# Layer norm tail fused into one Vector instruction; index-slot refill of the GINE edge pass moved from the Vector engine to the Scalar engine

A Trainium2 kernel in raw Bass, reviewed for correctness before it was run.

## The reference

~~~python
import numpy as np
import jax
import jax.numpy as jnp
def _softmax(x, axis=-1):
    return jax.nn.softmax(x, axis=axis)
def _gelu(x):
    return jax.nn.gelu(x, approximate=True)
def _silu(x):
    return jax.nn.silu(x)
def _sigmoid(x):
    return jax.nn.sigmoid(x)
def _layernorm(x, axis=-1, eps=1e-05):
    m = jnp.mean(x, axis=axis, keepdims=True)
    v = jnp.var(x, axis=axis, keepdims=True)
    return (x - m) / jnp.sqrt(v + eps)
def _scatter_add(tgt, idx, src, axis=0):
    return tgt.at[idx].add(src)
def _segment_sum(src, seg, n):
    return jax.ops.segment_sum(src, seg, n)
kernel_name = 'mk_gnn_preln_d2_gnn_r32_71ac7e'
def setup_inputs(seed: int=0):
    np.random.seed(seed)
    _w = jnp.asarray
    def _rec_inputs():
        import jax
        import jax.numpy as jnp
        _gk = jax.random.key(seed)
        x = -0.000202 + 1 * jax.random.normal(jax.random.fold_in(_gk, 1), (3125, 128), jnp.float32)
        _s = jax.random.randint(jax.random.fold_in(_gk, 2), (25000,), 0, 3125, jnp.int32)
        _d = jax.random.randint(jax.random.fold_in(_gk, 3), (25000,), 0, 3125, jnp.int32)
        _loop = jnp.arange(3125, dtype=jnp.int32)
        src = jnp.concatenate([_s, _d, _loop])
        dst = jnp.concatenate([_d, _s, _loop])
        _o = jnp.argsort(dst, stable=True)
        src = src[_o]
        dst = dst[_o]
        edge_attr_128 = 5.93493e-05 + 1.00006 * jax.random.normal(jax.random.fold_in(_gk, 11), (53125, 128), jnp.float32)
        return (x, src, dst, edge_attr_128)
    x, src, dst, edge_attr_128 = _rec_inputs()
    def _L0_gnn_setup():
        import jax, jax.numpy as jnp
        import numpy as np
        N_NODES = 50000
        def sage_conv(x, src, dst, Wl, bl, Wr, n_nodes):
            msg = x[src]
            summed = jax.ops.segment_sum(msg, dst, num_segments=n_nodes)
            ones = jnp.ones((src.shape[0], 1), dtype=x.dtype)
            cnt = jax.ops.segment_sum(ones, dst, num_segments=n_nodes)
            agg = summed / jnp.maximum(cnt, 1.0)
            return agg @ Wl.T + bl + x @ Wr.T
        key = jax.random.key(seed)
        ks = jax.random.split(key, 12)
        d = 128
        E = 25000
        x = jax.random.normal(ks[0], (N_NODES, d), dtype=jnp.float32)
        edge_index = jax.random.randint(ks[1], (2, E), 0, N_NODES, dtype=jnp.int64)
        s = 0.05
        mk = lambda k: jax.random.normal(k, (d, d), dtype=jnp.float32) * s
        return {'x': x, 'edge_index': edge_index, 'W1l': mk(ks[2]), 'b1': jnp.zeros((d,), jnp.float32), 'W1r': mk(ks[3]), 'W2l': mk(ks[4]), 'b2': jnp.zeros((d,), jnp.float32), 'W2r': mk(ks[5]), 'W3l': mk(ks[6]), 'b3': jnp.zeros((d,), jnp.float32), 'W3r': mk(ks[7])}
    _L0_gnn_all = _L0_gnn_setup()
    _L0_gnn_in = {k: v for k, v in _L0_gnn_all.items() if k in ('W1l', 'b1', 'W1r', 'W2l', 'b2', 'W2r', 'W3l', 'b3', 'W3r')}
    del _L0_gnn_all
    def _L1_gnn_setup():
        import jax, jax.numpy as jnp
        import numpy as np
        N = 50000
        E = 18750
        D = 128
        def _mlp(x, W1, b1, W2, b2):
            h = jax.nn.gelu(x @ W1 + b1, approximate=False)
            return h @ W2 + b2
        key = jax.random.key(seed)
        ks = jax.random.split(key, 12)
        s = 1.0 / np.sqrt(D)
        inp = {'x': jax.random.normal(ks[0], (N, D), dtype=jnp.float32), 'edge_index': jax.random.randint(ks[1], (2, E), 0, N, dtype=jnp.int64), 'edge_attr': jax.random.normal(ks[2], (E, D), dtype=jnp.float32), 'We1': jax.random.uniform(ks[3], (D, D), jnp.float32, -s, s), 'be1': jax.random.uniform(ks[4], (D,), jnp.float32, -s, s), 'We2': jax.random.uniform(ks[5], (D, D), jnp.float32, -s, s), 'be2': jax.random.uniform(ks[6], (D,), jnp.float32, -s, s), 'Wu1': jax.random.uniform(ks[7], (D, D), jnp.float32, -s, s), 'bu1': jax.random.uniform(ks[8], (D,), jnp.float32, -s, s), 'Wu2': jax.random.uniform(ks[9], (D, D), jnp.float32, -s, s), 'bu2': jax.random.uniform(ks[10], (D,), jnp.float32, -s, s), 'eps': jnp.zeros((1,), dtype=jnp.float32)}
        return inp
    _L1_gnn_all = _L1_gnn_setup()
    _L1_gnn_in = {k: v for k, v in _L1_gnn_all.items() if k in ('We1', 'be1', 'We2', 'be2', 'Wu1', 'bu1', 'Wu2', 'bu2', 'eps')}
    del _L1_gnn_all
    return {'x': x, 'src': src, 'dst': dst, 'edge_attr_128': edge_attr_128, 'L0_gnn_W1l': _L0_gnn_in['W1l'], 'L0_gnn_b1': _L0_gnn_in['b1'], 'L0_gnn_W1r': _L0_gnn_in['W1r'], 'L0_gnn_W2l': _L0_gnn_in['W2l'], 'L0_gnn_b2': _L0_gnn_in['b2'], 'L0_gnn_W2r': _L0_gnn_in['W2r'], 'L0_gnn_W3l': _L0_gnn_in['W3l'], 'L0_gnn_b3': _L0_gnn_in['b3'], 'L0_gnn_W3r': _L0_gnn_in['W3r'], 'L1_gnn_We1': _L1_gnn_in['We1'], 'L1_gnn_be1': _L1_gnn_in['be1'], 'L1_gnn_We2': _L1_gnn_in['We2'], 'L1_gnn_be2': _L1_gnn_in['be2'], 'L1_gnn_Wu1': _L1_gnn_in['Wu1'], 'L1_gnn_bu1': _L1_gnn_in['bu1'], 'L1_gnn_Wu2': _L1_gnn_in['Wu2'], 'L1_gnn_bu2': _L1_gnn_in['bu2'], 'L1_gnn_eps': _L1_gnn_in['eps']}
def reference(x, src, dst, edge_attr_128, L0_gnn_W1l, L0_gnn_b1, L0_gnn_W1r, L0_gnn_W2l, L0_gnn_b2, L0_gnn_W2r, L0_gnn_W3l, L0_gnn_b3, L0_gnn_W3r, L1_gnn_We1, L1_gnn_be1, L1_gnn_We2, L1_gnn_be2, L1_gnn_Wu1, L1_gnn_bu1, L1_gnn_Wu2, L1_gnn_bu2, L1_gnn_eps):
    import jax
    import jax.numpy as jnp
    def _L0_gnn_ref(x, edge_index, W1l, b1, W1r, W2l, b2, W2r, W3l, b3, W3r):
        import jax, jax.numpy as jnp
        import numpy as np
        N_NODES = 50000
        def sage_conv(x, src, dst, Wl, bl, Wr, n_nodes):
            msg = x[src]
            summed = jax.ops.segment_sum(msg, dst, num_segments=n_nodes)
            ones = jnp.ones((src.shape[0], 1), dtype=x.dtype)
            cnt = jax.ops.segment_sum(ones, dst, num_segments=n_nodes)
            agg = summed / jnp.maximum(cnt, 1.0)
            return agg @ Wl.T + bl + x @ Wr.T
        src, dst = (edge_index[0], edge_index[1])
        n = x.shape[0]
        h = jax.nn.relu(sage_conv(x, src, dst, W1l, b1, W1r, n))
        h = jax.nn.relu(sage_conv(h, src, dst, W2l, b2, W2r, n))
        return sage_conv(h, src, dst, W3l, b3, W3r, n)
    def _L1_gnn_ref(x, edge_index, edge_attr, We1, be1, We2, be2, Wu1, bu1, Wu2, bu2, eps):
        import jax, jax.numpy as jnp
        import numpy as np
        N = 50000
        E = 18750
        D = 128
        def _mlp(x, W1, b1, W2, b2):
            h = jax.nn.gelu(x @ W1 + b1, approximate=False)
            return h @ W2 + b2
        src, dst = (edge_index[0], edge_index[1])
        messages = _mlp(x[src] + edge_attr, We1, be1, We2, be2)
        aggregated = jax.ops.segment_sum(messages, dst, num_segments=x.shape[0])
        return _mlp((1.0 + eps) * x + aggregated, Wu1, bu1, Wu2, bu2)
    edge_index = jnp.stack([src, dst])
    h = jnp.maximum(_layernorm(x, axis=-1), 0.0)
    x = x + _L0_gnn_ref(h, edge_index, L0_gnn_W1l, L0_gnn_b1, L0_gnn_W1r, L0_gnn_W2l, L0_gnn_b2, L0_gnn_W2r, L0_gnn_W3l, L0_gnn_b3, L0_gnn_W3r)
    h = jnp.maximum(_layernorm(x, axis=-1), 0.0)
    x = x + _L1_gnn_ref(h, edge_index, edge_attr_128, L1_gnn_We1, L1_gnn_be1, L1_gnn_We2, L1_gnn_be2, L1_gnn_Wu1, L1_gnn_bu1, L1_gnn_Wu2, L1_gnn_bu2, L1_gnn_eps)
    return x
_drawn_inputs = setup_inputs
def setup_inputs(seed=0):
    import zlib
    import numpy as np
    out = dict(_drawn_inputs(seed))
    spreads = {'L0_gnn_b1': (0.0, 0.371), 'L0_gnn_b2': (0.0, 0.1), 'L0_gnn_b3': (0.0, 0.1)}
    factors = {'L1_gnn_bu1': 2.963}
    for name, (base, spread) in spreads.items():
        noise = np.random.default_rng([zlib.crc32(name.encode()), seed]).standard_normal(out[name].shape)
        drawn = base * np.exp(spread * noise) if base else spread * noise
        out[name] = jnp.asarray(drawn.astype(out[name].dtype))
    for name, factor in factors.items():
        out[name] = (out[name] * factor).astype(out[name].dtype)
    return out
~~~

## The kernel before

This version passed the check below.

Parts that the change does not touch are left out, as marked.

~~~python
from contextlib import ExitStack
import numpy as np
import concourse.bass as bass
from concourse import mybir
ALU = mybir.AluOpType
ACT = mybir.ActivationFunctionType
AX = mybir.AxisListType
F32 = mybir.dt.float32
BF16 = mybir.dt.bfloat16
I32 = mybir.dt.int32
F16 = mybir.dt.float16
P = 128
D = 128
BANK = 512
EPS_LN = 1e-5
class Shapes:
    def __init__(self, n_nodes, n_edges):
        self.N, self.E = n_nodes, n_edges
        self.NP = 125
        self.NB = n_nodes // self.NP
        self.EP = 125
        self.TG = 5
# ... lines 23 to 31 left out
RING = 10
SB_RING = 5
PS_RING = 2
def semaphores(nc, ctx, prefix=""):
    taken = []
    def sem(name):
        taken.append(nc.alloc_semaphore(prefix + name))
# ... lines 39 to 46 left out
def gnn_kernel(nc, t, out):
    s = Shapes(t["x"].shape[0], t["src"].shape[0])
    table = nc.dram_tensor("table", (s.N, D), F32, kind="Internal").ap()
    counts = nc.dram_tensor("counts", (s.NB, s.N), F16, kind="Internal").ap()
    lists = {n: nc.dram_tensor("list_" + n, (P, s.NT + RING), dt, kind="Internal").ap()
             for n, dt in (("src_idx", I32), ("dst_abs", F32), ("dst_rel", F32))}
    engines = (nc.sync, nc.gpsimd, nc.scalar, nc.vector, nc.tensor)
    with ExitStack() as ctx:
        k = {}
        def tensors(ctx, **shapes):
            for name, (shape, dt) in shapes.items():
                again = "_2" if name in k else ""
                k[name] = ctx.enter_context(nc.sbuf_tensor(name + again, shape, dt))
        k["ps"] = ctx.enter_context(nc.psum_tensor("ps", [P, 8 * BANK], F32))
# ... lines 61 to 64 left out
        with ExitStack() as first:
            tensors(first, x=([P, s.NB * D], F32), iota=([P, BANK], F32), iota16=([P, BANK], F16),
                    zeros=([P, BANK], BF16), src_idx=([P, s.NT + RING], I32), dst_abs=([P, s.NT], F32),
                    dst_rel=([P, s.NT], F32))
            prepare(nc, s, t, k)
            save_lists(nc, s, k, lists)
            layer_norm(nc, s, k, "ln0")
        with ExitStack() as dense:
# ... lines 73 to 88 left out
            with nc.Else():
# ... lines 90 to 92 left out
                dense_layers(nc, s, k)
        tensors(ctx, src_idx=([P, s.NT + RING], I32), dst_abs=([P, s.NT], F32), dst_rel=([P, s.NT], F32),
                iota=([P, BANK], F32), zeros=([P, BANK], BF16), cnt1=([1, s.N], F32), hT=([P, s.N], F32),
                aT=([P, s.N + s.W], F32), rcntT=([P, s.N], F32), x=([P, s.NB * D], F32),
# ... lines 97 to 99 left out
        load_second(nc, s, t, k, lists)
        def edges(kind, name):
            for first in range(0, s.CH, 4):
                n = min(4, s.CH - first)
                zero_sums(nc, s, k, n)
                edge_pass(nc, s, t, k, table, kind, (first, n), f"{name}g{first}")
                take_sums(nc, s, k, first, n)
        with nc.If(spill):
            for e in engines:
                e.nop()
            edges("count", "cnt")
            take_counts(nc, s, k)
            turn_rows(nc, s, k, table, None, "turn0")
            for layer in (1, 2, 3):
                edges("sage", f"sage{layer}")
                sage_nodes(nc, s, k, table, layer)
        with nc.Else():
# ... lines 117 to 126 left out
        with nc.Else():
            for e in engines:
                e.nop()
            edge_pass(nc, s, t, k, table, "gine", None, "ginew")
        gine_nodes(nc, s, k, out)
def prepare(nc, s, t, k):
    with ExitStack() as ctx:
        def sb(name, shape, dt=F32):
            return ctx.enter_context(nc.sbuf_tensor(name, shape, dt))
# ... lines 136 to 147 left out
        G, T = s.NG, s.TG
# ... lines 149 to 172 left out
        def _(dve):
            n = [0]
            def step(ins):
                n[0] += 1
                ins.then_inc(ev, 1)
                dve.wait_ge(ev, n[0])
            step(dve.memset(k["src_idx"][:, :], 0))
            dve.wait_ge(edges_in, 32)
            step(dve.tensor_copy(srcf[0:G, :], ed["src"][0:G, :]))
            step(dve.tensor_copy(dstf[0:G, :], ed["dst"][0:G, :]))
            step(dve.tensor_reduce(col[0:G, 0:1], dstf[0:G, :], AX.X, ALU.min))
            step(dve.tensor_reduce(col[0:G, 1:2], dstf[0:G, :], AX.X, ALU.max))
            step(dve.tensor_scalar(relf[0:G, :], dstf[0:G, :], col[0:G, 0:1], None, ALU.subtract))
            step(dve.tensor_scalar(col[0:G, 3:4], col[0:G, 1:2], col[0:G, 0:1], float(s.W), ALU.subtract, ALU.is_ge))
            dve.wait_ge(turned, 1)
            for i, (dst, m) in enumerate((("src_idx", 0), ("dst_abs", 1), ("dst_rel", 2))):
                step(dve.tensor_copy(k[dst][0:s.EP, 0:s.NT].rearrange("p (g j) -> p j g", j=T),
                                     k["ps"][0:s.EP, m * BANK:m * BANK + T * G].rearrange("p (j g) -> p j g", j=T)))
            step(dve.tensor_copy(k["starts"][0:1, :], k["ps"][0:1, 3 * BANK:3 * BANK + G]))
            step(dve.tensor_reduce(viol[0:1, :], k["ps"][0:1, 3 * BANK + G:3 * BANK + 2 * G], AX.X, ALU.max))
            step(dve.tensor_copy(k["spill"][0:1, :], viol[0:1, :]))
            dve.wait_ge(made, 1)
            step(dve.tensor_copy(k["iota"][:, :], iota_i[:, :]))
            step(dve.tensor_copy(k["iota16"][:, :], iota_i[:, :]))
            dve.wait_ge(turned, 2)
            for i, w in enumerate(raw):
                step(dve.tensor_copy(k[w][:, :], k["ps"][:, 4 * BANK + i * D:4 * BANK + (i + 1) * D]))
            step(dve.tensor_scalar(k["eps1"][:, :], k["ps"][:, 6 * BANK:6 * BANK + 1], 1.0, None, ALU.add))
        @block.tensor
        def _(pe):
            pe.wait_ge(made, 4)
            pe.wait_ge(ev, 7)
            for m, a in enumerate((srcf, dstf, relf)):
                for j in range(T):
                    pe.transpose(k["ps"][0:s.EP, m * BANK + j * G:m * BANK + (j + 1) * G],
                                 a[0:G, j:s.EP * T:T], k["ident"][0:G, 0:G])
            pe.transpose(k["ps"][0:1, 3 * BANK:3 * BANK + G], col[0:G, 0:1], k["ident"][0:G, 0:G])
            pe.transpose(k["ps"][0:1, 3 * BANK + G:3 * BANK + 2 * G], col[0:G, 3:4],
                         k["ident"][0:G, 0:G]).then_inc(turned, 1)
            pe.wait_ge(loaded, 16 * 6)
            for i, w in enumerate(raw):
                pe.transpose(k["ps"][:, 4 * BANK + i * D:4 * BANK + (i + 1) * D], raw[w][:, :], k["ident"][:, :])
            pe.wait_ge(small, 16 * 4)
            pe.matmul(k["ps"][:, 6 * BANK:6 * BANK + 1], k["ones"][0:1, :], epst[0:1, 0:1],
                      start=True, stop=True).then_inc(turned, 1)
def layer_norm(nc, s, k, name):
    with ExitStack() as ctx:
        st = ctx.enter_context(nc.sbuf_tensor(name + "_st", [P, 4, s.NB], F32))
        sq = ctx.enter_context(nc.sbuf_tensor(name + "_sq", [P, s.NB, D], F32))
        sem = semaphores(nc, ctx, name)
        dn, rt = sem("_dn"), sem("_rt")
        block = ctx.enter_context(nc.Block())
        x = k["x"][0:s.NP, :].rearrange("p (b d) -> p b d", d=D)
        h = k["hn"][0:s.NP, :].rearrange("p (b d) -> p b d", d=D)
        q = sq[0:s.NP, :, :]
        def bc(i):
            return st[0:s.NP, i, :].rearrange("p (b a) -> p b a", a=1).to_broadcast([s.NP, s.NB, D])
        @block.vector
        def _(dve):
            n = [0]
            def step(ins):
                n[0] += 1
                ins.then_inc(dn, 1)
                dve.wait_ge(dn, n[0])
            step(dve.tensor_reduce(st[0:s.NP, 0, :], x, AX.X, ALU.add))
            step(dve.tensor_scalar(st[0:s.NP, 1, :], st[0:s.NP, 0, :], 1.0 / D, None, ALU.mult))
            step(dve.tensor_tensor(h, x, bc(1), ALU.subtract))
            step(dve.tensor_tensor(q, h, h, ALU.mult))
            step(dve.tensor_reduce(st[0:s.NP, 2, :], q, AX.X, ALU.add))
            step(dve.tensor_scalar(st[0:s.NP, 3, :], st[0:s.NP, 2, :], 1.0 / D, EPS_LN, ALU.mult, ALU.add))
            dve.wait_ge(rt, 1)
            step(dve.reciprocal(st[0:s.NP, 1, :], st[0:s.NP, 0, :]))
            step(dve.tensor_tensor(q, h, bc(1), ALU.mult))
            step(dve.tensor_scalar(h, q, 0.0, None, ALU.max))
        @block.scalar
        def _(act):
            act.wait_ge(dn, 6)
            act.activation(st[0:s.NP, 0, :], st[0:s.NP, 3, :], ACT.Sqrt).then_inc(rt, 1)
def turn_rows(nc, s, k, table, weight, name):
    with ExitStack() as ctx:
        sem = semaphores(nc, ctx, name)
        turned, kept, mixed, out_ready, stored = sem("t"), sem("k"), sem("m"), sem("o"), sem("s")
        g = ctx.enter_context(nc.sbuf_tensor(name + "_g", [P, s.NB, D], F32))
        block = ctx.enter_context(nc.Block())
        per = BANK // D
        nch = -(-s.NB // per)
        @block.tensor
        def _(pe):
            for c in range(nch):
                for b in range(c * per, min(s.NB, (c + 1) * per)):
                    ins = pe.transpose(k["ps"][:, (c % 7) * BANK + (b % per) * D:(c % 7) * BANK + (b % per) * D + s.NP],
                                       k["hn"][0:s.NP, b * D:(b + 1) * D], k["ident"][0:s.NP, 0:s.NP])
                ins.then_inc(turned, 1)
            if weight:
                for b in range(s.NB):
                    if b % per == 0:
                        pe.wait_ge(kept, nch)
                        if b:
                            pe.wait_ge(out_ready, b // per)
                    o = k["ps"][0:s.NP, (7 * BANK + (b % per) * D):(7 * BANK + (b % per + 1) * D)]
                    pe.matmul(o, k["hT"][:, b * s.NP:(b + 1) * s.NP], k[weight][:, :], start=True, stop=False)
                    ins = pe.matmul(o, k["ones"][0:1, 0:s.NP], k["be1"][0:1, :], start=False, stop=True)
                    if b % per == per - 1 or b == s.NB - 1:
                        ins.then_inc(mixed, 1)
        @block.vector
        def _(dve):
            hT = k["hT"][:, :].rearrange("f (b p) -> f b p", b=s.NB)
            for c in range(nch):
                nb = min(per, s.NB - c * per)
                dve.wait_ge(turned, c + 1)
                dve.tensor_copy(hT[:, c * per:c * per + nb, :],
                                k["ps"][:, (c % 7) * BANK:(c % 7) * BANK + nb * D].rearrange(
                                    "f (b q) -> f b q", q=D)[:, :, 0:s.NP]).then_inc(kept, 1)
            if weight:
                for c in range(nch):
                    nb = min(per, s.NB - c * per)
                    dve.wait_ge(mixed, c + 1)
                    dve.tensor_copy(g[0:s.NP, c * per:c * per + nb, :],
                                    k["ps"][0:s.NP, 7 * BANK:7 * BANK + nb * D].rearrange("p (b d) -> p b d", d=D)).then_inc(out_ready, 1)
        @block.sync
        def _(sp):
            src = k["hn"][0:s.NP, :].rearrange("p (b d) -> p b d", d=D)
            if weight:
                src = g[0:s.NP, :, :]
                sp.wait_ge(out_ready, nch)
            sp.dma_start(table.rearrange("(b p) d -> p b d", p=s.NP), src).then_inc(stored, 16)
            sp.wait_ge(stored, 16)
def zero_sums(nc, s, k, n):
    with ExitStack() as ctx:
        block = ctx.enter_context(nc.Block())
        @block.tensor
        def _(pe):
            for c in range(n):
                pe.matmul(k["ps"][:, c * BANK:(c + 1) * BANK], k["zeros"][:, 0:P], k["zeros"][:, :],
# ... lines 307 to 315 left out
def tile_loop(eng, s, step):
    n = s.NT // RING
    with eng.Fori(0, n) as i:
        for j in range(RING):
            step(i, j)
    for j in range(s.NT - n * RING):
        step(n, j)
def ahead(s, i, j, d):
    if isinstance(i, int) and i * RING + j + d >= s.NT:
        return None
    return (i, j + d) if j + d < RING else (i + 1, j + d - RING)
def edge_pass(nc, s, t, k, table, kind, chunks, name):
    windowed = chunks is None
    first, n_ch = chunks or (0, 0)
    W = s.W if windowed else sum(chunk(s, first + c) for c in range(n_ch))
    gine, sage = kind == "gine", kind == "sage"
    R, Z = SB_RING, PS_RING
    OR = R if windowed else 1
    LEAD = RING - OR
    TC = s.TG + 1
    dst = k["dst_rel"] if windowed else k["dst_abs"]
    with ExitStack() as ctx:
        def sb(n, shape, dt=F32):
            return ctx.enter_context(nc.sbuf_tensor(name + n, shape, dt))
        sem = semaphores(nc, ctx, name)
        onehot = sb("_oh", [P, OR, W])
        oh_ready, agg_done, added = sem("_oh_ready"), sem("_agg_done"), sem("_added")
        if kind != "count":
            rows = sb("_rows", [P, RING, D])
            slot_idx = sb("_idx", [P, RING], I32)
            slot_ready, started = sem("_slot_ready"), sem("_started")
            gathered = [sem(f"_gathered{j}") for j in range(RING)]
        if gine:
            ea = sb("_ea", [P, 2, s.TG * D])
# ... lines 350 to 353 left out
            eaT_ps, eaT_ready = sem("_eaT_ps"), sem("_eaT_ready")
            z_ready, pre_ready, msg_ready = sem("_z_ready"), sem("_pre_ready"), sem("_msg_ready")
        def z_ps(j):
            return k["ps"][0:s.EP, (6 + j % Z) * BANK:(6 + j % Z) * BANK + D]
        def t_ps(j):
            return k["ps"][:, (4 + j % Z) * BANK:(4 + j % Z) * BANK + s.EP]
        block = ctx.enter_context(nc.Block())
        if kind != "count":
            @block.gpsimd
            def _(pool):
                def step(i, j):
                    pool.wait_ge(slot_ready, i * RING + j + 1)
                    pool.sem_inc(started, 1)
                    pool.indirect_dma_start(
                        out=rows[0:s.EP, j, :], out_offset=None, in_=table,
                        in_offset=bass.IndirectOffsetOnAxis(ap=slot_idx[0:s.EP, j:j + 1], axis=0),
                    ).then_inc(gathered[j], 16)
                tile_loop(pool, s, step)
        if gine:
            @block.sync
            def _(sp):
                def load(i, h):
                    g = i * 2 + h
                    sp.wait_ge(eaT_ps, g * s.TG + 1)
                    sp.dma_start(ea[0:s.EP, h, :],
                                 t["edge_attr_128"][bass.ds(g * (s.EP * s.TG), s.EP * s.TG), :].rearrange(
                                     "(p j) d -> p (j d)", j=s.TG)).then_inc(ea_in[h], 16)
                with sp.Fori(0, s.NG // 2) as i:
                    for h in range(2):
                        load(i, h)
                load(s.NG // 2, 0)
        @block.vector
        def _(dve):
            dve.sem_inc(oh_ready, OR)
            if windowed:
                dve.memset(k["aT"][:, :], 0.0).then_inc(added, 2)
            def add_window(i, h):
                g = 2 * i + h
                base = dve.value_load(k["starts"][0:1, bass.ds(g, 1)], min_val=0, max_val=s.N - 1)
                window = k["aT"][:, bass.ds(base, s.W)]
                dve.wait_ge(agg_done, (g + 1) * s.TG + OR)
                dve.wait_ge(added, g + 2)
                dve.tensor_tensor(window, window, k["ps"][:, h * BANK:h * BANK + s.W], ALU.add).then_inc(added, 1)
            if gine:
                dve.sem_inc(pre_ready, R)
            if kind != "count":
                dve.tensor_copy(slot_idx[0:s.EP, 0:LEAD], k["src_idx"][0:s.EP, 0:LEAD]).then_inc(slot_ready, LEAD)
            def step(i, j):
                tt = i * RING + j
                dve.wait_ge(agg_done, tt + 1)
                if windowed:
                    dve.tensor_scalar(onehot[0:s.EP, j % OR, :], k["iota"][0:s.EP, 0:W], dst[0:s.EP, bass.ds(tt, 1)],
                                      None, ALU.is_equal).then_inc(oh_ready, 1)
                else:
                    for c in range(n_ch):
                        w = chunk(s, first + c)
                        ins = dve.tensor_scalar(onehot[0:s.EP, 0, c * BANK:c * BANK + w], k["iota"][0:s.EP, 0:w],
                                                float((first + c) * BANK), dst[0:s.EP, bass.ds(tt, 1)],
                                                ALU.add, ALU.is_equal)
                    ins.then_inc(oh_ready, 1)
                if kind != "count":
                    q = (j + LEAD) % RING
                    dve.tensor_copy(slot_idx[0:s.EP, q:q + 1],
                                    k["src_idx"][0:s.EP, bass.ds(tt + LEAD, 1)]).then_inc(slot_ready, 1)
                if gine:
                    dve.wait_ge(z_ready, tt + 1 + Z)
                    dve.wait_ge(gathered[j], (i + 1) * 16)
                    dve.wait_ge(msg_ready, tt + 1)
                    dve.tensor_tensor(pre[0:s.EP, j % R, :], z_ps(j), rows[0:s.EP, j, :],
                                      ALU.add).then_inc(pre_ready, 1)
                if windowed and j == s.TG + 3:
                    add_window(i, 0)
            if not windowed:
                tile_loop(dve, s, step)
            else:
                n = s.NT // RING
                with dve.Fori(0, n) as i:
                    for j in range(RING):
                        step(i, j)
                    add_window(i, 1)
                for j in range(s.NT - n * RING):
                    step(n, j)
                add_window(n, 0)
        if gine:
            @block.scalar
            def _(act):
                act.sem_inc(eaT_ready, R)
                act.sem_inc(msg_ready, R)
                def turn_out(i, j):
                    tt = i * RING + j
                    act.wait_ge(eaT_ps, tt + 1 + TC)
                    act.copy(eaT[:, j % R, 0:s.EP], t_ps(j)).then_inc(eaT_ready, 1)
                def step(i, j):
                    tt = i * RING + j
                    act.wait_ge(pre_ready, tt + 1 + R)
                    act.wait_ge(agg_done, tt + 1)
                    act.activation(msg[0:s.EP, j % R, :], pre[0:s.EP, j % R, :], ACT.Gelu).then_inc(msg_ready, 1)
                    a = ahead(s, i, j, 3)
                    if a:
                        turn_out(*a)
                for j in range(3):
                    turn_out(0, j)
                tile_loop(act, s, step)
        @block.tensor
        def _(pe):
            pe.sem_inc(agg_done, OR)
            if gine:
                pe.sem_inc(eaT_ps, TC)
                pe.sem_inc(z_ready, Z)
            def turn(i, j):
                tt = i * RING + j
                if j % s.TG == 0:
                    pe.wait_ge(ea_in[j // s.TG], (i + 1) * 16)
                pe.wait_ge(eaT_ready, tt + 1 + R - Z)
                pe.transpose(t_ps(j), ea[0:s.EP, j // s.TG, (j % s.TG) * D:(j % s.TG + 1) * D],
                             k["ident"][0:s.EP, 0:s.EP]).then_inc(eaT_ps, 1)
            def mix(i, j):
                tt = i * RING + j
                pe.wait_ge(eaT_ready, tt + 1 + R)
                pe.wait_ge(pre_ready, tt + 1 + R - Z)
                pe.matmul(z_ps(j), eaT[:, j % R, 0:s.EP], k["We1"][:, :], start=True, stop=True).then_inc(z_ready, 1)
            def step(i, j):
                tt = i * RING + j
                if gine:
                    a = ahead(s, i, j, 3)
                    if a:
                        turn(*a)
                    a = ahead(s, i, j, 2)
                    if a:
                        mix(*a)
                if windowed and j % s.TG == 0:
                    pe.wait_ge(added, 2 * i + j // s.TG + 1)
                pe.wait_ge(oh_ready, tt + 1 + OR)
                if gine:
                    pe.wait_ge(msg_ready, tt + 1 + R)
                    message = msg[0:s.EP, j % R, :]
                elif sage:
                    pe.wait_ge(gathered[j], (i + 1) * 16)
                    message = rows[0:s.EP, j, :]
                else:
                    message = k["ones"][0:s.EP, :]
                if windowed:
                    h = j // s.TG
                    ins = pe.matmul(k["ps"][:, h * BANK:h * BANK + s.W], message, onehot[0:s.EP, j % OR, :],
                                    start=j % s.TG == 0, stop=j % s.TG == s.TG - 1)
                else:
                    for c in range(n_ch):
                        w = chunk(s, first + c)
                        ins = pe.matmul(k["ps"][:, c * BANK:c * BANK + w], message,
                                        onehot[0:s.EP, j % OR, c * BANK:c * BANK + w],
                                        start=False, stop=False, skip_group_check=True)
                ins.then_inc(agg_done, 1)
            if gine:
                for j in range(3):
                    turn(0, j)
                for j in range(2):
                    mix(0, j)
            tile_loop(pe, s, step)
def take_counts(nc, s, k):
    with ExitStack() as ctx:
# ... lines 514 to 516 left out
        def _(dve):
            dve.tensor_copy(k["cnt1"][0:1, :], k["aT"][0:1, 0:s.N]).then_inc(done, 1)
            dve.wait_ge(done, 1)
            dve.tensor_scalar(k["aT"][:, 0:s.N], k["aT"][:, 0:s.N], 1.0, None, ALU.max).then_inc(done, 1)
            dve.wait_ge(done, 2)
            dve.reciprocal(k["rcntT"][:, :], k["aT"][:, 0:s.N]).then_inc(done, 1)
            dve.wait_ge(done, 3)
def sage_nodes(nc, s, k, table, layer):
    last = layer == 3
    with ExitStack() as ctx:
# ... lines 527 to 535 left out
        def _(dve):
            for c in range(s.CH):
                dve.tensor_tensor(cols("aT", c), cols("aT", c), cols("rcntT", c), ALU.mult).then_inc(mean_ready, 1)
            for q in range(nq):
                nb = min(per, s.NB - q * per)
# ... lines 541 to 566 left out
def gine_nodes(nc, s, k, out):
    with ExitStack() as ctx:
# ... lines 569 to 578 left out
        def _(dve):
            for c in range(s.CH):
                dve.wait_ge(msg_mixed, c + 1)
                dve.scalar_tensor_tensor(out=cols("rcntT", c), in0=cols("hT", c), scalar=k["eps1"][:, 0:1],
                                         in1=cols("ps", c), op0=ALU.mult, op1=ALU.add).then_inc(u_ready, 1)
            for q in range(nq):
                w = min(per, s.NB - q * per) * D
# ... lines 586 to 615 left out
def save_lists(nc, s, k, lists):
    with ExitStack() as ctx:
# ... lines 618 to 620 left out
        def _(sp):
            sp.dma_start(lists["src_idx"][:, :], k["src_idx"][:, :]).then_inc(stored, 16)
            for n in ("dst_abs", "dst_rel"):
                sp.dma_start(lists[n][0:s.EP, 0:s.NT], k[n][0:s.EP, :]).then_inc(stored, 16)
            sp.wait_ge(stored, 48)
def load_second(nc, s, t, k, lists):
    with ExitStack() as ctx:
        sem = semaphores(nc, ctx)
        loaded, made = sem("second_loaded"), sem("second_made")
        iota_i = ctx.enter_context(nc.sbuf_tensor("iota_i2", [P, BANK], I32))
        block = ctx.enter_context(nc.Block())
        @block.sync
        def _(sp):
            sp.dma_start(k["src_idx"][:, :], lists["src_idx"][:, :]).then_inc(loaded, 16)
            for n in ("dst_abs", "dst_rel"):
                sp.dma_start(k[n][0:s.EP, :], lists[n][0:s.EP, 0:s.NT]).then_inc(loaded, 16)
# ... lines 637 to 658 left out
def dense_keys(nc, s, t, k):
    main, half, tail = s.DG // 2, s.EP * s.DT, s.EP
    with ExitStack() as ctx:
        def sb(name, shape, dt=F32):
            return ctx.enter_context(nc.sbuf_tensor("dk_" + name, shape, dt))
# ... lines 664 to 686 left out
        def _(dve):
# ... lines 688 to 692 left out
            for part, groups in (("m", 2), ("t", 1)):
                src, dst, qi, q, r, fix, key = (w[n, part][:, :] for n in ("src", "dst", "qi", "q", "r", "fix", "key"))
                step(dve.tensor_copy(src, raw["src", part][:, :]))
                step(dve.tensor_copy(dst, raw["dst", part][:, :]))
                step(dve.tensor_scalar(r, src, -float(s.NP // 2), 1.0 / s.NP, ALU.add, ALU.mult))
                step(dve.tensor_copy(qi, r))
                step(dve.tensor_copy(q, qi))
                step(dve.scalar_tensor_tensor(out=r, in0=q, scalar=-float(s.NP), in1=src, op0=ALU.mult, op1=ALU.add))
                step(dve.tensor_scalar(fix, r, float(s.NP), None, ALU.is_ge))
                step(dve.tensor_tensor(q, q, fix, ALU.add))
                step(dve.scalar_tensor_tensor(out=r, in0=fix, scalar=-float(s.NP), in1=r, op0=ALU.mult, op1=ALU.add))
                step(dve.tensor_scalar(fix, r, 0.0, None, ALU.is_lt))
                step(dve.tensor_tensor(q, q, fix, ALU.subtract))
                step(dve.scalar_tensor_tensor(out=r, in0=fix, scalar=float(s.NP), in1=r, op0=ALU.mult, op1=ALU.add))
                e = ends[part]
                for h in range(groups):
                    n = half if part == "m" else tail
                    d = w["dst", part][:, h * n:(h + 1) * n]
                    step(dve.tensor_reduce(e[:, h:h + 1], d, AX.X, ALU.min))
                    step(dve.tensor_reduce(e[:, 2 + h:3 + h], d, AX.X, ALU.max))
                    kk = w["key", part][:, h * n:(h + 1) * n]
                    step(dve.tensor_scalar(kk, d, e[:, h:h + 1], float(s.NB), ALU.subtract, ALU.mult))
                    step(dve.tensor_tensor(kk, kk, w["q", part][:, h * n:(h + 1) * n], ALU.add))
            n_main.append(n_main[0])
# ... lines 717 to 726 left out
            G = s.DG
            step(dve.memset(viol[:, :, :], 0.0))
            lo, hi = row[:, 0, :], row[:, 1, :]
            step(dve.tensor_tensor(viol[:, 0, :], hi, lo, ALU.subtract))
            step(dve.tensor_scalar(viol[:, 0, :], viol[:, 0, :], float(s.DW), None, ALU.is_ge))
            step(dve.tensor_tensor(viol[:, 1, 0:G], lo[:, 1:G + 1], hi[:, 0:G], ALU.is_lt))
            step(dve.tensor_tensor(viol[:, 4, 0:G], lo[:, 1:G + 1], lo[:, 0:G], ALU.subtract))
            step(dve.tensor_scalar(steps[:, 0:G], viol[:, 4, 0:G], float(s.NB), None, ALU.mult))
            n_main.append(n_main[0])
            step(dve.tensor_copy(k["dstarts"][:, :], lo))
            step(dve.tensor_scalar(viol[:, 2, 0:G], viol[:, 4, 0:G], float(s.DW), None, ALU.is_ge))
            step(dve.tensor_tensor(viol[:, 5, 0:G - 1], lo[:, 2:G + 1], hi[:, 0:G - 1], ALU.is_le))
            step(dve.tensor_scalar(viol[:, 3, 0:1], lo[:, 0:1], 0.0, None, ALU.is_gt))
            step(dve.tensor_scalar(viol[:, 3, 1:2], lo[:, G:G + 1], float(s.N - s.DW), None, ALU.is_lt))
            step(dve.tensor_reduce(top[:, 0:1], viol[:, 0:4, :].rearrange("a b c -> a (b c)"), AX.X, ALU.max))
            step(dve.tensor_reduce(top[:, 1:2], viol[:, 5, :], AX.X, ALU.max))
            step(dve.tensor_tensor(top[:, 0:1], top[:, 0:1], top[:, 1:2], ALU.max))
            step(dve.tensor_copy(top[:, 1:2], k["spill"][:, :]))
            step(dve.tensor_tensor(top[:, 0:1], top[:, 0:1], top[:, 1:2], ALU.max))
            step(dve.tensor_copy(k["spill"][:, :], top[:, 0:1]))
            dve.wait_ge(turned, 2)
# ... lines 748 to 769 left out
def build_adjacency(nc, s, k):
    U = 4
    CREDIT = U - 1
    EVEN = s.NP + s.NP % 2
    cols = s.NB * s.DW
    G = s.DG
    with ExitStack() as ctx:
        sem = semaphores(nc, ctx, "adj_")
        keys = ctx.enter_context(nc.sbuf_tensor("key_onehot", [P, U, s.DT, cols], F16))
        lows = ctx.enter_context(nc.sbuf_tensor("low_onehot", [P, U, s.DT, P], F16))
        nexts = ctx.enter_context(nc.sbuf_tensor("next_onehot", [P, U, s.DT, s.NB], F16))
        iota_i = ctx.enter_context(nc.sbuf_tensor("iota_i3", [P, BANK], I32))
        iota = ctx.enter_context(nc.sbuf_tensor("iota_16", [P, BANK], F16))
# ... lines 783 to 803 left out
        def _(dve):
            def group(i, gg):
                g = U * i + gg
                dve.wait_ge(summed, g + 1)
                for j in range(tiles(g)):
                    tt = g * s.DT + j
                    dve.tensor_scalar(keys[0:s.EP, gg, j, :], iota[0:s.EP, 0:cols], k["key"][0:s.EP, bass.ds(tt, 1)],
                                      None, ALU.is_equal)
                    ins = dve.tensor_scalar(lows[0:s.EP, gg, j, 0:EVEN], iota[0:s.EP, 0:EVEN],
                                            k["low"][0:s.EP, bass.ds(tt, 1)], None, ALU.is_equal)
                if not (isinstance(g, int) and g == 0):
                    wide = [s.EP, s.DT, s.NB]
                    ins = dve.tensor_tensor(
                        nexts[0:s.EP, gg, :, :],
                        iota[0:s.EP, 0:s.NB].rearrange("p (a b) -> p a b", a=1).to_broadcast(wide),
                        k["next_key"][0:s.EP, bass.ds((g - 1) * s.DT, s.DT)].rearrange(
                            "p (j a) -> p j a", a=1).to_broadcast(wide), ALU.is_equal)
                ins.then_inc(onehots, 1)
# ... lines 822 to 842 left out
        def _(act):
            act.sem_inc(kept, U)
            def group(i, gg):
                g = U * i + gg
                start = act.value_load(k["dstarts"][0:1, bass.ds(g, 1)], min_val=0, max_val=s.N - 1)
                act.wait_ge(summed, g + 1 + CREDIT)
                act.wait_ge(kept, g + U)
                act.copy(k["adj"][:, :, bass.ds(start, s.DW)],
                         k["ps"][:, bank(gg):bank(gg) + cols].rearrange("p (w b) -> p b w", b=s.NB)).then_inc(kept, 1)
            group_loop(act, group)
def dense_counts(nc, s, k, counts):
    with ExitStack() as ctx:
        sem = semaphores(nc, ctx, "dc_")
        c16 = ctx.enter_context(nc.sbuf_tensor("c16", [s.NB, s.N], F16))
        one16 = ctx.enter_context(nc.sbuf_tensor("one16", [s.NB, 1], F16))
# ... lines 858 to 865 left out
        def _(dve):
            dve.memset(one16[:, :], 1.0).then_inc(made, 1)
            dve.wait_ge(done, 1)
            dve.tensor_scalar(k["rcnt"][0:s.NP, :], k["ps"][0:s.NP, 0:s.NB], 1.0, None, ALU.max).then_inc(made, 1)
            dve.wait_ge(made, 2)
            dve.reciprocal(k["rcnt"][0:s.NP, :], k["rcnt"][0:s.NP, :])
# ... lines 872 to 879 left out
def count_row(nc, s, k, counts):
    with ExitStack() as ctx:
        sem = semaphores(nc, ctx, "cr_")
        c16 = ctx.enter_context(nc.sbuf_tensor("c16r", [s.NB, s.N], F16))
        one16 = ctx.enter_context(nc.sbuf_tensor("one16r", [s.NB, 1], F16))
# ... lines 885 to 903 left out
def dense_layers(nc, s, k):
    per = BANK // D
    NQ = -(-s.NB // per)
    L = 3
    with ExitStack() as ctx:
        def sb(name, shape, dt=F32):
            return ctx.enter_context(nc.sbuf_tensor(name, shape, dt))
# ... lines 911 to 921 left out
        D_BANK, O_BANK, T_BANK, R_BANK = (0, 1), 2, 3, 4
# ... lines 923 to 991 left out
        def _(act):
            def turned(l, q):
# ... lines 994 to 997 left out
                if n:
                    act.wait_ge(r_ready, n)
                act.copy(turn[:, 0:blocks(q) * s.NP], ps[:, T_BANK * BANK:T_BANK * BANK + blocks(q) * s.NP]
                         ).then_inc(hT_kept, 1)
            def split_high(l, q):
                if l:
                    act.wait_ge(summed, l * NQ)
                    act.wait_ge(h_ready, (l - 1) * NQ + q + 1)
                act.copy(part(0, q), rows(k["hn"], q)).then_inc(high, 1)
            for q in range(NQ):
                split_high(0, q)
                turned(0, q)
            for l in range(1, L + 1):
                for q in range(NQ):
# ... lines 1012 to 1014 left out
                    if l == L and q:
                        act.wait_ge(o_ready, n)
                    act.copy(turn[:, 0:blocks(q) * s.NP],
                             ps[:, D_BANK[n % 2] * BANK:D_BANK[n % 2] * BANK + blocks(q) * s.NP]).then_inc(agg_kept, 1)
                    if l < L:
# ... lines 1020 to 1026 left out
        def _(dve):
# ... lines 1028 to 1038 left out
            for q in range(NQ):
                split_rest(0, q)
                keep_root(0, q)
            count = [0]
            for l in range(1, L + 1):
                for q in range(NQ):
# ... lines 1045 to 1051 left out
                    for j in range(blocks(q)):
                        b = q * per + j
                        ins = dve.scalar_tensor_tensor(
                            out=k["hn"][0:s.NP, b * D:(b + 1) * D],
                            in0=ps[0:s.NP, O_BANK * BANK + j * D:O_BANK * BANK + (j + 1) * D],
                            scalar=k["rcnt"][0:s.NP, b:b + 1], in1=root[0:s.NP, b * D:(b + 1) * D],
                            op0=ALU.mult, op1=ALU.add)
                    if l == L:
                        ins.then_inc(h_ready, 1)
                        continue
                    ins.then_inc(scaled, 1)
                    count[0] += 1
                    dve.wait_ge(scaled, count[0])
                    dve.tensor_scalar(rows(k["hn"], q), rows(k["hn"], q), 0.0, None, ALU.max).then_inc(h_ready, 1)
                    if ends:
                        for c in range(2, NQ - 1):
# ... lines 1068 to 1080 left out
INPUTS = ("x", "src", "dst", "edge_attr_128", "L0_gnn_W1l", "L0_gnn_b1", "L0_gnn_W1r", "L0_gnn_W2l", "L0_gnn_b2",
          "L0_gnn_W2r", "L0_gnn_W3l", "L0_gnn_b3", "L0_gnn_W3r", "L1_gnn_We1", "L1_gnn_be1", "L1_gnn_We2",
          "L1_gnn_be2", "L1_gnn_Wu1", "L1_gnn_bu1", "L1_gnn_Wu2", "L1_gnn_bu2", "L1_gnn_eps")
def kernel(**inputs):
# ... lines 1085 to 1088 left out
    for name in INPUTS:
        a = np.ascontiguousarray(inputs[name])
        arrays["in_" + name] = a
        t[name] = nc.dram_tensor("in_" + name, a.shape, mybir.dt.from_np(a.dtype), kind="ExternalInput").ap()
    out = nc.dram_tensor("out", inputs["x"].shape, F32, kind="ExternalOutput").ap()
# ... lines 1094 to 1097 left out
~~~

## The change

The change takes work off the Vector engine. In the layer norm, the multiply by the reciprocal deviation and the ReLU become one `scalar_tensor_tensor` that clamps first and scales afterwards, which gives the same result because the scale is positive. In the GINE edge pass, the per-tile copy that feeds `slot_idx` to the gather queue moves to the Scalar engine, gated on the same `agg_done` count. The Vector engine's `msg_ready` wait before it writes `pre` is dropped, because its `agg_done` wait at the top of the step already implies it.

~~~diff
--- before.py
+++ after.py
@@ -241,10 +241,9 @@
             step(dve.tensor_reduce(st[0:s.NP, 2, :], q, AX.X, ALU.add))
             step(dve.tensor_scalar(st[0:s.NP, 3, :], st[0:s.NP, 2, :], 1.0 / D, EPS_LN, ALU.mult, ALU.add))
             dve.wait_ge(rt, 1)
             step(dve.reciprocal(st[0:s.NP, 1, :], st[0:s.NP, 0, :]))
-            step(dve.tensor_tensor(q, h, bc(1), ALU.mult))
-            step(dve.tensor_scalar(h, q, 0.0, None, ALU.max))
+            step(dve.scalar_tensor_tensor(out=h, in0=h, scalar=0.0, in1=bc(1), op0=ALU.max, op1=ALU.mult))
         @block.scalar
         def _(act):
             act.wait_ge(dn, 6)
             act.activation(st[0:s.NP, 0, :], st[0:s.NP, 3, :], ACT.Sqrt).then_inc(rt, 1)
@@ -410,16 +409,15 @@
                         ins = dve.tensor_scalar(onehot[0:s.EP, 0, c * BANK:c * BANK + w], k["iota"][0:s.EP, 0:w],
                                                 float((first + c) * BANK), dst[0:s.EP, bass.ds(tt, 1)],
                                                 ALU.add, ALU.is_equal)
                     ins.then_inc(oh_ready, 1)
-                if kind != "count":
+                if sage:
                     q = (j + LEAD) % RING
                     dve.tensor_copy(slot_idx[0:s.EP, q:q + 1],
                                     k["src_idx"][0:s.EP, bass.ds(tt + LEAD, 1)]).then_inc(slot_ready, 1)
                 if gine:
                     dve.wait_ge(z_ready, tt + 1 + Z)
                     dve.wait_ge(gathered[j], (i + 1) * 16)
-                    dve.wait_ge(msg_ready, tt + 1)
                     dve.tensor_tensor(pre[0:s.EP, j % R, :], z_ps(j), rows[0:s.EP, j, :],
                                       ALU.add).then_inc(pre_ready, 1)
                 if windowed and j == s.TG + 3:
                     add_window(i, 0)
@@ -444,10 +442,13 @@
                     act.wait_ge(eaT_ps, tt + 1 + TC)
                     act.copy(eaT[:, j % R, 0:s.EP], t_ps(j)).then_inc(eaT_ready, 1)
                 def step(i, j):
                     tt = i * RING + j
+                    act.wait_ge(agg_done, tt + 1)
+                    q = (j + LEAD) % RING
+                    act.copy(slot_idx[0:s.EP, q:q + 1],
+                             k["src_idx"][0:s.EP, bass.ds(tt + LEAD, 1)]).then_inc(slot_ready, 1)
                     act.wait_ge(pre_ready, tt + 1 + R)
-                    act.wait_ge(agg_done, tt + 1)
                     act.activation(msg[0:s.EP, j % R, :], pre[0:s.EP, j % R, :], ACT.Gelu).then_inc(msg_ready, 1)
                     a = ahead(s, i, j, 3)
                     if a:
                         turn_out(*a)
~~~

## The check

The check is the build for the chip, then a run in the instruction-level simulator with its race detector on. The run must end, and the outputs must be finite and agree with the reference within bounds. The ways it can end:

A. it passes
B. a data race: two accesses to the same memory (SBUF, PSUM or DRAM) that nothing orders, a PSUM bank conflict among them
C. a semaphore race: a wait that different increments can meet, or an increment or clear that is not ordered with a wait and can change what the wait sees
D. deadlock or hang: instructions wait on each other for ever, whether the build finds the cycle, the simulator stops, or the run times out
E. NaN or inf turns up in an output or on the way
F. wrong values: finite, but they differ from the reference by more than the check allows
G. a read of memory that was never written or still holds another tile's data, or an access out of bounds
H. the build refuses the kernel: no space, an operand or instruction that the hardware rules do not allow, or a check of the builder such as low-precision accumulation
I. the chip stops the program with an error

## The review, before the run

**Layer norm.** `max(h, 0) * rstd` equals `max(h * rstd, 0)` for positive `rstd`, and the added epsilon keeps the root above zero. The instruction is elementwise in place, as other calls in the file are. `in0` and `out` are contiguous, and `bc(1)` is a two-level pattern. The Scalar engine waits for `dn` at 6, and the six steps before that are untouched. The reciprocal is followed by its own `dn` wait inside `step`. Safe.

**`pre`, with the `msg_ready` wait removed.** Slot `j % R` was last read by the Gelu of tile tt-5. The Vector step begins with `dve.wait_ge(agg_done, tt + 1)`. With OR = 5 credits in the windowed pass, that means the aggregation of tile tt-5 is done. The Tensor engine issued that matmul after `pe.wait_ge(msg_ready, tt + 1 + R)` for the same tile, so the Gelu is ordered transitively. With OR = 1 the wait is stronger. Safe.

**`msg`.** The `agg_done` wait only moves earlier within the Scalar step and still precedes the activation. Safe.

**`slot_idx` and `rows` reuse.** At step tt the Scalar engine writes slot (j+5) % 10, last used by tile tt-5. `agg_done >= tt + 1` implies that tile's aggregation, hence its Gelu, its `pre` add and its `gathered` wait. Both the index bytes and the row buffer are free by then. The initial Vector write covers slots 0 to 4, and the first Scalar write goes to slot 5, so these two do not overlap.

**Bounds and dtype.** The largest read column is NT-1+5 in the windowed pass, inside NT+10. Indices stay below 3125, exact in fp32 on the Scalar engine.

**Deadlock.** The gather of tile T needs the Scalar copy of step T-5, which needs the Gelu of step T-6 and the aggregation of tile T-10. All lie earlier in the pipeline, so there is no cycle.

**`slot_ready`.** This deserves the least trust. Its first LEAD = 5 counts still come from the Vector engine: `dve.tensor_copy(slot_idx[0:s.EP, 0:LEAD], ...).then_inc(slot_ready, LEAD)`. In the GINE pass every later count now comes from the Scalar engine. Before the change one in-order engine produced all of them.

Nothing orders the first Scalar increment after the Vector one:
- The Scalar prologue waits on `eaT_ps`, which depends on Tensor transposes and the Sync engine's load of `ea`.
- Those depend on `ea_in`, on initial credits from the Tensor and Scalar engines, and on nothing from the Vector engine.
- In step 0, `act.wait_ge(agg_done, tt + 1)` asks for 1, met by `pe.sem_inc(agg_done, OR)`.
- The slot copy then increments `slot_ready`. The first wait on Vector work, `act.wait_ge(pre_ready, tt + 1 + R)`, comes after it.

The gather queue's first wait is `pool.wait_ge(slot_ready, i * RING + j + 1)`, which is 1. Either the Vector's +5 or the Scalar's +1 can meet it. If the Scalar's +1 arrives first, the gather reads `slot_idx[:, 0]` before it is written, and a count meant to announce slot 5 releases tile 0.

The ambiguity ends there. The second Scalar increment needs `pre_ready` at 7 credits' worth of progress past tile 0's Gelu, and waits for 2 to 5 need the Vector's count. From tile 5 on, the sum 5 + (T-4) = T+1 is right.

By timing the Vector probably arrives first. Its `aT` memset covers over 3125 fp32 columns, about 3.5 µs, followed by a small copy. The Scalar side waits for a 320 KB load plus transposes and copies. That makes the values likely correct, but it is not an ordering. The other pipeline semaphores of this pass visibly get their starting credits from the engine that later increments them; this one no longer does. A detector that reasons about which increments can meet a wait should object. A detector that judged only by observed arrival order would let it through.

A 0.23, B 0.09, C 0.58, D 0.02, E 0.01, F 0.02, G 0.03, H 0.02, I 0.00

Forecast: C

## The result

The version failed with a semaphore race.

~~~text
SemaphoreRace: Activation (I-10084) increments semaphore 103:ginew_slot_ready from 5 to 6 and is not ordered after Pool (I-9701)'s wait for it >= 1, which can be met by DVE (I-9839) (incremented it to 5) and also by this update: on hardware the wait may pass after either.
~~~

## The repair

A later version passed the same check. Against the failing version:

~~~diff
--- before.py
+++ after.py
@@ -389,19 +389,19 @@
             def add_window(i, h):
                 g = 2 * i + h
                 base = dve.value_load(k["starts"][0:1, bass.ds(g, 1)], min_val=0, max_val=s.N - 1)
                 window = k["aT"][:, bass.ds(base, s.W)]
                 dve.wait_ge(agg_done, (g + 1) * s.TG + OR)
                 dve.wait_ge(added, g + 2)
                 dve.tensor_tensor(window, window, k["ps"][:, h * BANK:h * BANK + s.W], ALU.add).then_inc(added, 1)
             if gine:
                 dve.sem_inc(pre_ready, R)
-            if kind != "count":
+            if sage:
                 dve.tensor_copy(slot_idx[0:s.EP, 0:LEAD], k["src_idx"][0:s.EP, 0:LEAD]).then_inc(slot_ready, LEAD)
             def step(i, j):
                 tt = i * RING + j
                 dve.wait_ge(agg_done, tt + 1)
                 if windowed:
                     dve.tensor_scalar(onehot[0:s.EP, j % OR, :], k["iota"][0:s.EP, 0:W], dst[0:s.EP, bass.ds(tt, 1)],
                                       None, ALU.is_equal).then_inc(oh_ready, 1)
                 else:
                     for c in range(n_ch):
@@ -446,18 +446,19 @@
                     act.wait_ge(agg_done, tt + 1)
                     q = (j + LEAD) % RING
                     act.copy(slot_idx[0:s.EP, q:q + 1],
                              k["src_idx"][0:s.EP, bass.ds(tt + LEAD, 1)]).then_inc(slot_ready, 1)
                     act.wait_ge(pre_ready, tt + 1 + R)
                     act.activation(msg[0:s.EP, j % R, :], pre[0:s.EP, j % R, :], ACT.Gelu).then_inc(msg_ready, 1)
                     a = ahead(s, i, j, 3)
                     if a:
                         turn_out(*a)
+                act.copy(slot_idx[0:s.EP, 0:LEAD], k["src_idx"][0:s.EP, 0:LEAD]).then_inc(slot_ready, LEAD)
                 for j in range(3):
                     turn_out(0, j)
                 tile_loop(act, s, step)
         @block.tensor
         def _(pe):
             pe.sem_inc(agg_done, OR)
             if gine:
                 pe.sem_inc(eaT_ps, TC)
                 pe.sem_inc(z_ready, Z)
~~~

## Which parts matter

Each of these was run through the same check:

- only the part of the repair at lines 398 to 398 (from `if kind != "count":`) of the failing version: read memory that it had not written, or went out of bounds ("RuntimeError: Attempt to read data for sbuf tensor ginew_idx (id: 149) accessed memory that's potentially conflicting with /   - turn3_g (line 254, ")
- only the part of the repair at lines 455 to 455 (from `for j in range(3):`) of the failing version: failed with a data race ("RaceCondition: Single-core race (core 0) / WRITE(ginew_idx) without proper synchronization with prior op WRITE(ginew_idx) which is Activation instruction #279, but this WRITE is only synchronized with Activation instructions through #278. / Prior Instruction I-10070 : ACT TensorCopy out=[dt.int32@ginew_idx_set:[[10, 125], [1, 5]]] in=[dt.int32@src_idx_2_set:[[435, 125], [1, 5]]]  update:S[ginew_slot_ready]+=5")

## Why

**The fault.** In the GINE pass `slot_ready` has two producers on two engines. The Vector engine still seeds it with `dve.tensor_copy(slot_idx[0:s.EP, 0:LEAD], k["src_idx"][0:s.EP, 0:LEAD]).then_inc(slot_ready, LEAD)`. Here `LEAD = RING - OR` is 10 - 5 = 5. After the change, every later count comes from the Scalar engine's `act.copy(slot_idx[0:s.EP, q:q + 1], ...).then_inc(slot_ready, 1)`.

The gather queue opens with `pool.wait_ge(slot_ready, i * RING + j + 1)`. That value is 1 only at i = 0, j = 0, so the wait in the message guards tile 0. Either producer can satisfy it: the Vector's +5 or the first Scalar +1.

Nothing places that first Scalar +1 after the Pool wait or after the Vector copy:
- The prologue `turn_out` calls wait on `eaT_ps`, fed by Tensor transposes. These hang on the Sync load, on Scalar credits and copies, and on Tensor credits.
- At step 0, `act.wait_ge(agg_done, tt + 1)` asks for 1, and `pe.sem_inc(agg_done, OR)` gives 5.
- `act.wait_ge(pre_ready, tt + 1 + R)`, the first wait on Vector work, stands after the slot copy.

In the simulated run the Vector came first: "incremented it to 5", then the Scalar took it "from 5 to 6". The checker objects to the order not being guaranteed. In the opposite order, a count announcing column 5 would release the gather that reads column 0.

The ambiguity is confined to the start. The second Scalar count follows the step 0 wait for `pre_ready` of 6. The sixth count needs the first `pre` add, which needs `gathered[0]`, which needs the Pool to have passed its first wait. That add also follows the seeding copy in Vector program order.

**The repair.** It moves the seeding copy. Line 398 becomes `if sage:`, so the Vector no longer seeds in the GINE pass. The Scalar engine gains `act.copy(slot_idx[0:s.EP, 0:LEAD], ...).then_inc(slot_ready, LEAD)` before its prologue. All counts then come from one engine in program order. The first count is +5 and arrives with columns 0 to 4 written, so it alone meets the waits for 1 to 5. This cures the ordering and does not merely quiet the check.

Both halves are needed, as the partial runs show:
- With only line 398, no seeding copy remains in the GINE pass. The run stopped on a read of `ginew_idx` in memory "potentially conflicting with" `turn3_g`. By the code, the first Scalar +1 released the gather of column 0, which nobody had written.
- With only the new Scalar copy, two engines write columns 0 to 4. The run reported unsynchronised `WRITE(ginew_idx)` accesses. The prior one is the Scalar's five-column copy. The printed text does not name the later one; by the code it is the Vector's copy. That version would also carry five surplus counts, which no run above isolates.

**Unrelated lines.** The fused layer norm, the dropped `msg_ready` wait and the earlier `agg_done` wait are untouched by the repair, and the repaired version passed with them.

**Not settled.** No run shows the Scalar count arriving first in the full failing version. The message names only the windowed pass. Part of the code that selects the other GINE path is left out, so nothing here shows whether that path met the same check.

## On a chip

It can do harm: the Trainium skill's "Trainium Architecture — The Big Picture" says the engines run in parallel and synchronise only through semaphores, so the Scalar count could reach the Pool wait first and tile 0 could be gathered with whatever bytes lie in `slot_idx[:, 0]`, giving wrong rows or a wild address. By the code the Vector has only a memset, two credits and a small copy to finish while the Scalar waits for a load and transposes, and the simulated run had the Vector first, so the harm may be rare. No chip run is shown.

## The review in hindsight

The review was right. The deciding step was listing the producers of `slot_ready` after the move and asking which of them could meet the first wait: "Either the Vector's +5 or the Scalar's +1 can meet it." It closed the question by following the Scalar prologue and step 0 to show that no wait on Vector work comes before the first increment.

It also separated likely timing from guaranteed order, and the tool's "from 5 to 6" matches its guess that the Vector arrives first.

One step is inaccurate. The review says the second Scalar increment "needs `pre_ready` at 7 credits' worth of progress". Step 0 waits for `tt + 1 + R`, which is 6. The value 7 belongs to step 1's Gelu, which comes after the second increment. The conclusion stands with 6, since the sixth count already requires the first `pre` add.

## What to carry to other kernels

When a refill moves to another engine, find every increment of its semaphore, including the prologue's seed of several counts, and check that they all come from one engine in order or that something orders them. Test the first waits with numbers: if a later producer's first +1 can meet a wait meant for the seed, the code has a race even when the simulated run shows the right order. Move the seeding write and its count together: here dropping the old one alone left the buffer's first columns unwritten, and adding the new one alone made two unordered writers.
